# A change to a kernel

A Trainium2 kernel in Tile. Each change is traced through the code before it is run; then its result is given, and at the end why.

## The inputs

From the reference program:

~~~python
kernel_name = 'mk_gps_d1_gnn_r16_c44b5e'
~~~

The reference program's inputs, by name, type and shape:

~~~text
x: float32 [3125, 512]
src: int32 [53125]
dst: int32 [53125]
L0_gnn_Wq: float32 [2, 512, 512]
L0_gnn_bq: float32 [2, 512]
L0_gnn_Wk: float32 [2, 512, 512]
L0_gnn_Wv: float32 [2, 512, 512]
L0_gnn_Wo: float32 [2, 512, 512]
L0_gnn_bo: float32 [2, 512]
L0_gnn_W1: float32 [2, 128, 512]
L0_gnn_b1: float32 [2, 128]
L0_gnn_W2: float32 [2, 512, 128]
L0_gnn_b2: float32 [2, 512]
L0_gnn_g1: float32 [2, 512]
L0_gnn_beta1: float32 [2, 512]
L0_gnn_g2: float32 [2, 512]
L0_gnn_beta2: float32 [2, 512]
L0_gnn_ln_g: float32 [512]
L0_gnn_ln_b: float32 [512]
L0_mix_Wq: float32 [512, 512]
L0_mix_bq: float32 [512]
L0_mix_Wk: float32 [512, 512]
L0_mix_bk: float32 [512]
L0_mix_Wv: float32 [512, 512]
L0_mix_bv: float32 [512]
L0_mix_Wp: float32 [512, 512]
L0_mix_bp: float32 [512]
L0_ffn_Wg: float32 [512, 8]
L0_ffn_bg: float32 [8]
L0_ffn_W1: float32 [8, 512, 128]
L0_ffn_b1: float32 [8, 128]
L0_ffn_W2: float32 [8, 128, 512]
L0_ffn_b2: float32 [8, 512]
~~~

## The kernel

This version passes the check below. Parts that the changes do not touch are left out, as marked.

~~~python
from contextlib import ExitStack
import concourse.bass as bass
import concourse.tile as tile
from concourse import mybir
from concourse._compat import with_exitstack
from concourse.masks import make_identity
F32 = mybir.dt.float32
BF16 = mybir.dt.bfloat16
I32 = mybir.dt.int32
AF = mybir.ActivationFunctionType
OP = mybir.AluOpType
AX = mybir.AxisListType
PSUM = bass.MemoryType.PSUM
N = 3125
D = 512
H = 8
DH = 64
L = 2
NP = H // 2
# ... lines 20 to 23 left out
NX = 8
FX = 128
GT = 4
P = 128
TILES = [(t, min(P, N - t * P)) for t in range((N + P - 1) // P)]
FT = len(TILES)
CAPS = [44, 26, 23, 22, 21, 20, 20, 19, 19, 18, 18, 18, 17, 17, 16, 16, 15, 15,
        15, 14, 14, 13, 12, 11, 10]
OFFS = [sum(CAPS[:t]) for t in range(FT + 1)]
SLOTS = OFFS[FT]
MAXB = 26
DEGS = 64
ACT_CHUNKS = (1, 3, 4)
G = 2
LANES = ((5, 5), (4, 6))
PAD = 64
EP, EQ = 125, 425
FGROUPS = [(t, min(GT, FT - t)) for t in range(0, FT, GT)]
# ... lines 42 to 47 stand in the diff
NG = len(GROUPS)
CHUNKS = [(c, min(512, N - c)) for c in range(0, N, 512)]
EC = NE // R
EG = 4
ZF = 1910
TAB = 128 * 40 * ZF
assert NT * R == N and EC * R == NE and N * N + EG * R <= TAB and N * N + EG * R < 2**24
LAYER_COLS = 29
BQ, BO, B2, G1, BE1, G2, BE2, B1 = 0, 4, 8, 12, 16, 20, 24, 28
XB1 = LAYER_COLS * L
NCOLS = XB1 + NX
ROW_BQ, ROW_BK, ROW_BV, ROW_BP, ROW_G, ROW_B = range(6)
def rows_by_partition(ap, r0, n):
    return bass.AP(tensor=ap.tensor, offset=ap.offset + r0 * ap.shape[-1],
                   ap=[[0, n], [1, ap.shape[-1]]])
# ... lines 63 to 69 stand in the diff
    make_identity(nc, ident)
    epst = const.tile([128, 1], F32, name="epst")
    nc.vector.memset(epst, EPS)
    colt = const.tile([128, NCOLS], F32, name="colt")
    nc.scalar.dma_start(colt, cols)
    rec = const.tile([P, FT, 4], I32, name="rec")
    unfit = const.tile([1, 1], I32, name="unfit")
    srcp = tc.dram_tile([NE + PAD, 1], I32, name="srcp")
    recd = tc.dram_tile([FT * P, 4], I32, name="recd")
    base = tc.dram_tile([N, D], F32, name="base")
    zd = tc.dram_tile([N, D], F32, name="zd")
    ztd = tc.dram_tile([FT, 128, NP, P], F32, name="ztd")
    xb = tc.dram_tile([N, D], F32, name="xb")
    kvd = [tc.dram_tile([N, 2 * D], F32, name=f"kvd{l}") for l in range(L)]
    wqo = [const.tile([128, NP, D], F32, name=name) for name in ("wq", "wo")]
    idx = const.tile([P, SLOTS], I32, name="idx")
    mask = const.tile([P, SLOTS], BF16, name="mask")
    def apart(instructions, why):
        for i, a in enumerate(instructions):
            for o in instructions[:i]:
                tc.declare_no_dep(a.ins, o.ins, reason=why)
    def order_nodes(sp, pp):
        di = sp.tile([EP, EQ + 1], I32, name="di")
        nc.vector.memset(di[:, EQ:], 2 ** 20)
        nc.sync.dma_start(di[:EP - 1, :], bass.AP(tensor=dst.tensor, offset=dst.offset,
                                                  ap=[[EQ, EP - 1], [1, EQ + 1]]))
        nc.sync.dma_start(di[EP - 1:EP, :EQ], dst[(EP - 1) * EQ:].rearrange("(o c) -> o c", o=1))
        zero = sp.tile([1, PAD], I32, name="zero")
# ... lines 98 to 101 left out
        iota = sp.tile([P, P], F32, name="iota")
        nc.gpsimd.iota(iota, pattern=[[1, P]], base=0, channel_multiplier=0,
                       allow_small_or_imprecise_dtypes=True)
        iob = sp.tile([P, P], BF16, name="iob")
        nc.vector.tensor_copy(iob, iota)
        ones = sp.tile([P, P], F32, name="ones")
        nc.vector.memset(ones, 1.0)
        upper = sp.tile([P, P], F32, name="upper")
        nc.gpsimd.affine_select(out=upper, in_=ones, compare_op=OP.is_gt, fill=0.0, base=0,
                                pattern=[[1, P]], channel_multiplier=-1)
# ... lines 112 to 114 left out
        nc.vector.tensor_copy(upb, upper)
        yield
# ... lines 117 to 121 left out
        nc.vector.tensor_tensor(worse[:EP], df[:, :EQ], df[:, 1:], OP.is_gt)
        nc.vector.tensor_reduce(bad[:EP, 0:1], worse[:EP], AX.X, OP.max)
        LOW, HIGH = 64, 2 * FT
        part = sp.tile([EP, 2, EQ], I32, name="part")
        nc.vector.tensor_scalar(part[:, 0, :], di[:, :EQ], LOW - 1, None, op0=OP.bitwise_and)
        nc.vector.tensor_scalar(part[:, 1, :], di[:, :EQ], 6, None, op0=OP.logical_shift_right)
        pb = sp.tile([EP, 2, EQ], BF16, name="pb")
        nc.vector.tensor_copy(pb, part)
        yield
        deg_p = pp.tile([P, 512], F32, name="set_p", bufs=1)
        EB = 17
        for c0 in range(0, EQ, EB):
            hot = []
            for i, w in ((0, LOW), (1, HIGH)):
                hot.append(sp.tile([EP, EB, w], BF16, name=f"hot{i}", bufs=2))
                nc.vector.tensor_tensor(
                    hot[i], pb[:, i, c0:c0 + EB, None].to_broadcast([EP, EB, w]),
                    iob[:EP, None, :w].to_broadcast([EP, EB, w]), OP.is_equal)
            for c in range(EB):
                nc.tensor.matmul(deg_p[:LOW, :HIGH], lhsT=hot[0][:, c, :], rhs=hot[1][:, c, :],
                                 start=(c0 + c == 0), stop=(c0 + c == EQ - 1))
            yield
# ... lines 144 to 157 left out
            a = sp.tile(shape, dt, name="sums", tag="sums" + tag, bufs=3)
# ... lines 159 to 162 left out
                b = sp.tile(shape, dt, name="sums", tag="sums" + tag, bufs=3)
# ... lines 164 to 167 left out
        ahead = sums_before(deg, [P, FT], F32, "ah")
# ... lines 169 to 172 left out
        nc.gpsimd.iota(own, pattern=[[P, FT], [0, 4]], base=0, channel_multiplier=1)
# ... lines 174 to 185 left out
        more = sp.tile([P, DEGS], F32, name="more")
# ... lines 187 to 190 left out
        place = sp.tile([P, FT], F32, name="place")
        for t0 in range(0, FT, 8):
# ... lines 193 to 209 left out
        placei = sp.tile([P, FT], I32, name="placei")
        nc.vector.tensor_copy(placei, place)
        puts = []
# ... lines 213 to 222 left out
        nc.gpsimd.iota(slot, pattern=[[1, max(CAPS)]], base=0, channel_multiplier=0,
                       allow_small_or_imprecise_dtypes=True)
        gets = []
        for t in range(FT):
            sl = slice(OFFS[t], OFFS[t + 1])
            gets.append(nc.gpsimd.indirect_dma_start(
                out=idx[:, sl], out_offset=None, in_=srcp[:, :],
                in_offset=bass.IndirectOffsetOnAxis(ap=rec[:, t, 1:2], axis=0)))
# ... lines 231 to 246 left out
    nodes = [(t, n, slice(t * P, t * P + n)) for t, n in TILES]
    norms = {0: 3, 3: 9, 9: 17, 17: FT}
    with tc.tile_pool(name="set", bufs=1) as sp, \
            tc.tile_pool(name="set_p", bufs=1, space=PSUM) as qp, \
            tc.tile_pool(name="front", bufs=2) as mx, \
            tc.tile_pool(name="front_p", bufs=2, space=PSUM) as mp:
        steps = order_nodes(sp, qp)
        ordered = []
        def step(k=1):
            for _ in range(k):
                if not ordered and next(steps) == "flag":
                    ordered.append(True)
# ... lines 259 to 263 left out
        for node in nodes[:9]:
            load(*node)
# ... lines 266 to 270 left out
        for i, r in enumerate((ROW_BP, ROW_B)):
            nc.scalar.dma_start(rowb[:, i, :], rows_by_partition(rows, r, P))
        nc.gpsimd.tensor_add(rowb[:, 0, :], rowb[:, 0, :], rowb[:, 1, :])
        xT = [mx.tile([128, NP, P], F32, name=f"xT{t}", bufs=1) for t in range(FT)]
        def normed(t0, t1):
            mv = mx.tile([P, 9, 2], F32, name="mv")
            nc.vector.memset(mv, 1.0)
            for t, n, rs in nodes[t0:t1]:
# ... lines 279 to 287 left out
            for t, n, rs in nodes[t0:t1]:
                z = mx.tile([P, D], F32, name="z", bufs=3)
                nc.vector.tensor_scalar(z[:n], xr[t][:n], mv[:n, t - t0, 0:1],
                                        inv[:n, t - t0:t - t0 + 1], op0=OP.subtract, op1=OP.mult)
                nc.sync.dma_start(zd[rs, :], z[:n])
                ps = mp.tile([128, 512], F32, name="tr")
                for c in range(NP):
                    nc.tensor.transpose(ps[:, c * n:(c + 1) * n], z[:n, c * 128:(c + 1) * 128],
                                        ident[:n, :n])
                nc.scalar.copy(xT[t][:, :, :n], ps[:, :NP * n].rearrange("p (c r) -> p c r", c=NP))
                nc.sync.dma_start(ztd[t, :, :, :n], xT[t][:, :, :n])
                xo = mx.tile([P, D], F32, name="xo")
                nc.gpsimd.tensor_add(xo[:n], xr.pop(t)[:n], rowb[:n, 0, :])
                nc.sync.dma_start(xb[rs, :], xo[:n])
        for t, n, rs in nodes:
# ... lines 303 to 305 left out
            for i, name in enumerate("kv"):
# ... lines 307 to 310 left out
                nc.scalar.copy(kv[:n, (1 - i) * D:(2 - i) * D], ps[:n])
            nc.sync.dma_start(kvd[0][rs, :], kv[:n])
            step(3)
        for _ in steps:
            pass
    def layer_weights(l):
        for o, w in zip(wqo, (gnn_wq, gnn_wo)):
            nc.sync.dma_start(o, w[l].rearrange("(c p) m -> p c m", p=128))
    layer_weights(0)
    args = dict(rows=rows, gnn_wq=gnn_wq, gnn_wk=gnn_wk, gnn_wv=gnn_wv, gnn_wo=gnn_wo,
                gnn_w1=gnn_w1, gnn_w2=gnn_w2, mix_wq=mix_wq, mix_wk=mix_wk, mix_wv=mix_wv,
                mix_wp=mix_wp, wg=wg, bg=bg, w1=w1, w2=w2, b2=b2, out=out,
# ... lines 323 to 329 stand in the diff
class Groups:
    def __init__(self, tiles):
        self.tiles = tiles
    def __getitem__(self, key):
        p, c, s = key
        g = s.start // (GT * P)
        return self.tiles[g][p, c, s.start - g * GT * P:s.stop - g * GT * P]
# ... lines 337 to 343 stand in the diff
    main = ctx.enter_context(tc.tile_pool(name="main", bufs=1, reuse_waits="tile"))
    xmid = [tc.dram_tile([len(FGROUPS), 128, NP, GT * P], F32, name=f"xmid{l}") for l in range(L)]
    xin = tc.dram_tile([len(FGROUPS), 128, NP, GT * P], F32, name="xin")
    ctxt = main.tile([128, NP, 130], F32, name="ctxt")
    one = main.tile([3, P], BF16, name="one")
    nc.vector.memset(one, 1.0)
    nc.vector.memset(ctxt, 0.0)
    mixb = main.tile([128, L, NP], F32, name="mixb")
    for i, r in enumerate((ROW_BK, ROW_BQ)):
        nc.sync.dma_start(mixb[:, i, :], rows[r].rearrange("(c p) -> p c", p=128))
    def col(l, what, c=0):
        i = l * LAYER_COLS + what + c
        return colt[:, i:i + 1]
    def apart(instructions, why):
        for i, a in enumerate(instructions):
# ... lines 359 to 361 left out
    def evacuate(o, i):
        turn[0] += 1
        if turn[0] % 2:
            nc.scalar.copy(o, i)
        else:
            nc.vector.tensor_copy(o, i)
    def to_features(pool, tag, o, rows_sb, n, copy=None):
        ps = pool.tile([128, 512], F32, name="tr", tag=tag)
        for c in range(NP):
            nc.tensor.transpose(ps[:, c * n:(c + 1) * n], rows_sb[:n, c * 128:(c + 1) * 128],
                                ident[:n, :n])
        (copy or evacuate)(o, ps[:, :NP * n].rearrange("p (c r) -> p c r", c=NP))
# ... lines 374 to 384 left out
    def node(t):
        return rec[:TILES[t][1], t, 0:1]
    def keys_and_values(l, fx, xT, ws):
        puts = []
        with tc.tile_pool(name="kv", bufs=3, reuse_waits="tile") as kp, \
                tc.tile_pool(name="kv_p", bufs=2, space=PSUM, reuse_waits="tile") as pp:
            for t, n in [TILES[t0 + i] for t0, k in (FGROUPS[g] for g in FORDER) for i in range(k)]:
                if t % GT == 0:
                    gs = slice(t * P, min(N, (t + GT) * P))
                    nc.sync.dma_start(xin[t // GT, :, :, :gs.stop - gs.start], xT[:, :, gs])
                kv = kp.tile([P, 2 * D], F32, name="kv")
                for i, name in enumerate("kv"):
# ... lines 397 to 402 left out
                    else:
                        nc.scalar.copy(kv[:n, D:], ps[:n])
                puts.append(nc.gpsimd.indirect_dma_start(
                    out=kvd[l][:, :], out_offset=bass.IndirectOffsetOnAxis(ap=node(t), axis=0),
                    in_=kv[:n], in_offset=None))
        apart(puts, "rows of distinct nodes")
    def attention(l, stats, wq, wo, mixw):
        with tc.tile_pool(name="att", bufs=1, reuse_waits="tile") as ap, \
                tc.tile_pool(name="att_p", bufs=1, space=PSUM, reuse_waits="tile") as pp:
# ... lines 412 to 425 left out
                ps = pp.tile([P, 512], F32, name="tr")
# ... lines 427 to 433 left out
            def places(t):
# ... lines 435 to 442 left out
                if not l:
                    z = ap.tile([P, D], F32, name="part")
                    nc.gpsimd.indirect_dma_start(
                        out=z[:n], out_offset=None, in_=zd[:, :],
                        in_offset=bass.IndirectOffsetOnAxis(ap=node(t), axis=0))
# ... lines 448 to 463 left out
            class Block:
# ... lines 465 to 470 left out
                def scores(self, i):
# ... lines 472 to 478 left out
                    for k in range(g):
                        o = OFFS[self.t] + self.j0 + j + k
                        gets.append(nc.gpsimd.indirect_dma_start(
                            out=kv[:n, k, :], out_offset=None, in_=kvd[l][:, :],
                            in_offset=bass.IndirectOffsetOnAxis(ap=idx[:n, o:o + 1], axis=0)))
# ... lines 484 to 500 left out
                def weights(self):
                    n, w = self.n, self.w
                    sc = self.sc[:n, :, :w]
                    s = ap.tile([P, H], F32, name="s", bufs=3)
                    nc.vector.tensor_reduce(s[:n], sc, AX.X, OP.add)
                    if self.whole:
                        inverse_sum(s, n)
                        nc.vector.tensor_mul(sc, sc, s[:n, :, None].to_broadcast([n, H, w]))
                    self.s = s
# ... lines 510 to 522 left out
                def add_up(self, i):
# ... lines 524 to 527 left out
                    for k in range(g):
                        first, last = j + k == 0, j + k == self.w - 1
# ... lines 530 to 545 left out
            def together(a, b, o):
# ... lines 547 to 558 left out
                part = ap.tile([P, D], F32, name="part")
# ... lines 560 to 593 left out
            def weight(name, w):
# ... lines 595 to 605 left out
            def exponentials(o, ps, n):
                oh = o[:n].rearrange("p (h d) -> p h d", h=H)
                ph = ps[:n].rearrange("p (h d) -> p h d", h=H)
# ... lines 609 to 630 left out
            def contexts(t):
# ... lines 632 to 656 left out
                elif t == FT // 2:
                    rowv.append(ap.tile([P, D], F32, name="a"))
# ... lines 659 to 669 left out
            def mixed(t):
# ... lines 671 to 693 left out
                for b in range(2):
                    ph = po[:n, b, :260].rearrange("p (h d) -> p h d", h=4)
# ... lines 696 to 702 left out
                ps = pp.tile([128, 512], F32, name="tr")
# ... lines 704 to 728 left out
            steps, done, taken = beside(), 0, 0
            number = FT * each
# ... lines 731 to 740 left out
            for t, j0, w in todo + [(None, 0, 0)]:
# ... lines 742 to 746 left out
                for i in range(max(k, kb)):
# ... lines 748 to 755 left out
                    while (taken - each) * chunks < (number - each) * done and taken < number:
                        next(steps)
# ... lines 758 to 764 left out
                for _ in ending:
                    pass
                if before:
                    held.append(before)
                    if sum(b.w for b in held) == CAPS[before.t]:
# ... lines 770 to 774 left out
            for _ in ending:
                pass
            assert next(steps, None) is None and taken == number
            return xg
    def batch_norm(pool, xT, stats, l, g, be, tag):
# ... lines 780 to 789 left out
        for gi in FORDER:
            t0, k = FGROUPS[gi]
            for c in range(NP):
                xs = xT[:, c, t0 * P:min(N, (t0 + k) * P)]
# ... lines 794 to 796 left out
                else:
                    nc.vector.tensor_scalar(xs, xs, scale[:, c:c + 1], shift[:, c:c + 1],
                                            op0=OP.mult, op1=OP.add)
    def after_attention(l, fp, xT, stats, wa, wb):
        with tc.tile_pool(name="ff_p", bufs=3, space=PSUM, reuse_waits="tile") as pp:
            batch_norm(fp, xT, stats, l, G1, BE1, "a")
            stats = fp.tile([128, NP, len(FGROUPS), 6], F32, name="stats2")
            for i in FORDER:
                t0, k = FGROUPS[i]
                gs = slice(t0 * P, min(N, (t0 + k) * P))
                w = gs.stop - gs.start
                ph = pp.tile([FX, 512], F32, name="ph", bufs=2)
                for c in range(NP):
                    nc.tensor.matmul(ph[:, :w], lhsT=wa[:, c, :], rhs=xT[:, c, gs],
                                     start=(c == 0), stop=(c == NP - 1))
                hT = fp.tile([FX, GT * P], F32, name="hT", bufs=2)
                nc.scalar.activation(hT[:, :w], ph[:, :w], AF.Relu, bias=col(l, B1))
                for c in range(NP):
                    ps = pp.tile([128, 512], F32, name="ps")
                    nc.tensor.matmul(ps[:, :w], lhsT=wb[:, c * 128:(c + 1) * 128],
                                     rhs=hT[:, :w], start=True, stop=True)
                    nc.vector.scalar_tensor_tensor(xT[:, c, gs], ps[:, :w], col(l, B2, c),
                                                   xT[:, c, gs], op0=OP.add, op1=OP.add)
                    nc.vector.bn_stats(stats[:, c, i, :], xT[:, c, gs])
            batch_norm(fp, xT, stats, l, G2, BE2, "b")
    def load_experts(fp):
        w1t = fp.tile([128, NX, NP, FX], F32, name="w1t")
        w2t = fp.tile([FX, NX, D], F32, name="w2t")
        for e in range(NX):
            nc.sync.dma_start(w1t[:, e], w1[e].rearrange("(c p) f -> p c f", p=128))
            nc.sync.dma_start(w2t[:, e, :], w2[e])
        b2t = fp.tile([NX, D], F32, name="b2t")
        nc.sync.dma_start(b2t, b2)
        wgt = fp.tile([128, NP, NX], F32, name="wgt")
        nc.sync.dma_start(wgt, wg.rearrange("(c p) e -> p c e", p=128))
        bgt = fp.tile([P, NX], F32, name="bgt")
# ... lines 833 to 849 stand in the diff
                for i, (t, n) in enumerate(tiles):
                    ps = pp.tile([P, 512], F32, name="ps", tag="tr")
                    for c in range(NP):
                        nc.tensor.transpose(ps[:n, c * 128:(c + 1) * 128],
                                            xT[:, c, t * P:t * P + n], ident)
                    nc.scalar.copy(yall[:n, t, :], ps[:n])
                    row_stats(fp, yall[:n, t, :], mv[:n, i, :])
                yield
                inv = fp.tile([P, GT], F32, name="sd_y", bufs=2)
                nc.scalar.activation(inv, mv[:, :, 1], AF.Sqrt, bias=epst)
                nc.vector.reciprocal(inv, inv)
                for i, (t, n) in enumerate(tiles):
                    bt = fp.tile([P, D], F32, name="bt", bufs=4)
                    bx = fp.tile([P, D], F32, name="bx", bufs=3)
                    for o, held_in in ((bt, base), (bx, xb)):
                        nc.gpsimd.indirect_dma_start(
                            out=o[:n], out_offset=None, in_=held_in[:, :],
                            in_offset=bass.IndirectOffsetOnAxis(ap=node(t), axis=0))
                    nc.gpsimd.tensor_add(bt[:n], bt[:n], bx[:n])
                    y = yall[:n, t, :]
                    nc.vector.scalar_tensor_tensor(y, y, mv[:n, i, 0:1], gt[:n],
                                                   op0=OP.subtract, op1=OP.mult)
                    nc.vector.scalar_tensor_tensor(y, y, inv[:n, i:i + 1], bt[:n],
                                                   op0=OP.mult, op1=OP.add)
                    row_stats(fp, y, mv2[:n, i, :])
                yield
                sd = fp.tile([P, GT], F32, name="sd_z", bufs=2)
                nc.scalar.activation(sd, mv2[:, :, 1], AF.Sqrt, bias=epst)
                nc.vector.reciprocal(sd, sd)
                for i, (t, n) in enumerate(tiles):
# ... lines 880 to 885 stand in the diff
                        nc.tensor.matmul(pg[:n], lhsT=xT[:, c, t * P:t * P + n], rhs=wgt[:, c, :],
# ... lines 887 to 935 stand in the diff
                        py = pp.tile([P, 512], F32, name="py", bufs=3)
                        nc.tensor.matmul(py[:n], lhsT=hT[:, i * P:i * P + n], rhs=w2t[:, e, :],
# ... lines 938 to 955 stand in the diff
        stats = main.tile([128, NP, len(FGROUPS), 6], F32, name=f"stats{l}")
        wa = main.tile([128, NP, FX], F32, name="wa")
        wb = main.tile([FX, D], F32, name="wb")
        nc.sync.dma_start(wa, gnn_w1[l].rearrange("(c p) m -> p c m", p=128))
        nc.sync.dma_start(wb, gnn_w2[l])
        stay = attention(l, stats, *wqo, mixw)
        held.close()
        if l + 1 < L:
            mp = held.enter_context(tc.tile_pool(name="mixw", bufs=1, reuse_waits="tile"))
            mixw = [mp.tile([128, NP, D], F32, name=name) for name in ("wmq", "wmp")]
        with tc.tile_pool(name=f"x{l}", bufs=1, reuse_waits="tile") as fx:
            parts = [stay[g] if g in STAY else fx.tile([128, NP, GT * P], F32, name=f"xT{g}")
                     for g in range(len(FGROUPS))]
            xT = Groups(parts)
            for gi, (t0, k) in enumerate(FGROUPS):
                if gi not in STAY:
                    nc.gpsimd.dma_start(parts[gi], xmid[l][gi])
            if l + 1 < L:
# ... lines 974 to 978 left out
                for o, w in zip(mixw, (mix_wq, mix_wp)):
# ... lines 980 to 986 left out
            else:
                last(xT, *experts)
@with_exitstack
def dense_layers(ctx: ExitStack, tc: tile.TileContext, x, src, dst, rows,
                 gnn_wq, gnn_wk, gnn_wv, gnn_wo, gnn_w1, gnn_w2,
                 mix_wq, mix_wk, mix_wv, mix_wp, wg, bg, w1, w2, b2, out,
                 ident, epst, colt):
    nc = tc.nc
    sync_dep = mybir.DependencyInfo(mybir.DependencyClass.Sync, mybir.DependencyReason.DATA)
    idr = ident[:R, :R]
    const = ctx.enter_context(tc.tile_pool(name="dense", bufs=1))
    xT = const.tile([128, NP, N], F32, name="xT")
# ... lines 999 to 1001 left out
    table = tc.dram_tile([TAB, 1], F32, name="table")
    logs = tc.dram_tile([N, N], F32, name="logs")
    base = tc.dram_tile([N, D], F32, name="base")
    aggd = tc.dram_tile([N, D], F32, name="aggd")
# ... lines 1006 to 1009 left out
    def evacuate(o, i):
        turn[0] += 1
        if turn[0] % 2:
            nc.scalar.copy(o, i)
        else:
            nc.vector.tensor_copy(o, i)
    def to_features(pool, tag, o, rows_sb):
        ps = pool.tile([128, 512], F32, name="tr", tag=tag)
        for c in range(NP):
            nc.tensor.transpose(ps[:, c * R:(c + 1) * R], rows_sb[:, c * 128:(c + 1) * 128], idr)
        evacuate(o, ps[:, :NP * R].rearrange("p (c r) -> p c r", c=NP))
# ... lines 1021 to 1030 left out
    adj = tc.alloc_tile_pool(name="adj", bufs=1)
# ... lines 1032 to 1044 left out
    nc.vector.scalar_tensor_tensor(key, key, float(N), sf, op0=OP.mult, op1=OP.add)
# ... lines 1046 to 1049 left out
    nc.gpsimd.affine_select(out=lower, in_=lower, compare_op=OP.is_ge, fill=0.0, base=-1,
                            pattern=[[-1, R]], channel_multiplier=1)
    spare = adj.tile([R, EC], F32, name="spare")
    nc.gpsimd.iota(spare, pattern=[[0, EC]], base=N * N, channel_multiplier=1,
                   allow_small_or_imprecise_dtypes=True)
# ... lines 1055 to 1058 left out
    idx = adj.tile([R, EC], I32, name="idx")
    before = []
    with tc.tile_pool(name="adj_w", bufs=3) as wk, \
            tc.tile_pool(name="adj_p", bufs=4, space=PSUM) as pp:
        for c0 in range(0, EC, EG):
# ... lines 1064 to 1085 left out
            for g in range(n):
# ... lines 1087 to 1092 left out
                for o in before:
                    tc.add_manual_dep(st.ins, o.ins.name, sync_dep, reason="cells of the group before")
                now.append(st)
            before = now
    with tc.tile_pool(name="mix_w", bufs=1) as mw:
# ... lines 1098 to 1116 left out
        with tc.tile_pool(name="mix", bufs=1) as mx:
# ... lines 1118 to 1158 left out
            with tc.tile_pool(name="mo_p", bufs=2, space=PSUM) as mp:
                for t in range(NT):
# ... lines 1161 to 1170 left out
                    for b in range(2):
                        ph = po[:, b, :260].rearrange("p (h d) -> p h d", h=4)
# ... lines 1173 to 1202 left out
    def attention(l):
        with tc.tile_pool(name="att", bufs=1) as ap, \
                tc.tile_pool(name="att_p", bufs=2, space=PSUM) as pp:
            for pr in range(NP):
# ... lines 1207 to 1235 left out
                def gather(t, P, s):
                    av = pp.tile([R, 2, DH], F32, name="av")
                    held = []
                    def transposes(h, t0, n):
                        pt = pp.tile([R, 512], F32, name="pt")
# ... lines 1241 to 1246 left out
                    def sums():
# ... lines 1248 to 1267 left out
                later = []
# ... lines 1269 to 1279 left out
                    P = [ap.tile([R, N], F32, name=f"P{h}", tag="P", bufs=4) for h in range(2)]
# ... lines 1281 to 1316 left out
        for t0, n in GROUPS:
# ... lines 1318 to 1325 left out
    def after_attention(l):
        with tc.tile_pool(name="ff", bufs=1) as fp, \
                tc.tile_pool(name="ff_p", bufs=3, space=PSUM) as pp:
# ... lines 1329 to 1352 left out
            for i, (t0, n) in enumerate(GROUPS):
                gs = slice(t0 * R, (t0 + n) * R)
                ph = pp.tile([FX, 512], F32, name="ph", bufs=2)
# ... lines 1356 to 1358 left out
                hT = fp.tile([FX, GT * R], F32, name="hT", bufs=2)
# ... lines 1360 to 1371 left out
    with tc.tile_pool(name="fin", bufs=1) as fp:
        w1t = fp.tile([128, NX, NP, FX], F32, name="w1t")
        w2t = fp.tile([FX, NX, D], F32, name="w2t")
# ... lines 1375 to 1377 left out
        b2t = fp.tile([NX, D], F32, name="b2t")
        nc.scalar.dma_start(b2t, b2)
        wgt = fp.tile([128, NP, NX], F32, name="wgt")
        nc.scalar.dma_start(wgt, wg.rearrange("(c p) e -> p c e", p=128))
        bgt = fp.tile([R, NX], F32, name="bgt")
        nc.scalar.dma_start(bgt, rows_by_partition(bg, 0, R))
        gt = fp.tile([R, D], F32, name="gt")
        nc.scalar.dma_start(gt, rows_by_partition(rows, ROW_G, R))
        yall = fp.tile([R, NT, D], F32, name="yall")
        mv = fp.tile([R, NT, 2], F32, name="mv1")
        mv2 = fp.tile([R, NT, 2], F32, name="mv2")
        prob = fp.tile([R, NT, NX], F32, name="prob")
        combT = fp.tile([NX, N], F32, name="combT")
        with tc.tile_pool(name="fin_p", bufs=4, space=PSUM) as pp:
# ... lines 1392 to 1407 left out
            for t in range(NT):
# ... lines 1409 to 1412 left out
                pg = pp.tile([R, NX], F32, name="pg", bufs=2)
# ... lines 1414 to 1416 left out
                nc.vector.tensor_add(prob[:, t, :], pg, bgt)
            m = fp.tile([R, NT], F32, name="pm")
            wide = [R, NT, NX]
            nc.vector.tensor_reduce(m, prob, AX.X, OP.max)
            nc.vector.tensor_sub(prob, prob, m[:, :, None].to_broadcast(wide))
            nc.scalar.activation(prob, prob, AF.Exp)
            nc.vector.tensor_reduce(m, prob, AX.X, OP.add)
            nc.vector.reciprocal(m, m)
            nc.vector.tensor_mul(prob, prob, m[:, :, None].to_broadcast(wide))
            rank = fp.tile(wide, F32, name="rank")
            nc.vector.memset(rank, 0.0)
            for e in range(NX):
                more = fp.tile(wide, F32, name="more", bufs=2)
                pe = prob[:, :, e:e + 1]
                nc.vector.tensor_tensor(more[:, :, :e + 1], pe.to_broadcast([R, NT, e + 1]),
                                        prob[:, :, :e + 1], OP.is_gt)
                if e + 1 < NX:
                    nc.vector.tensor_tensor(more[:, :, e + 1:], pe.to_broadcast([R, NT, NX - 1 - e]),
                                            prob[:, :, e + 1:], OP.is_ge)
                nc.vector.tensor_add(rank, rank, more)
            nc.vector.scalar_tensor_tensor(prob, rank, 1.5, prob, op0=OP.is_lt, op1=OP.mult)
            for t in range(NT):
                pc = pp.tile([NX, R], F32, name="pc", bufs=2)
                nc.tensor.transpose(pc, prob[:, t, :], idr)
                evacuate(combT[:, t * R:(t + 1) * R], pc)
        with tc.tile_pool(name="exp_p", bufs=2, space=PSUM) as pp:
            for t0, n in GROUPS:
                gs = slice(t0 * R, (t0 + n) * R)
                for j in range(n):
                    t = t0 + j
                    pb = pp.tile([R, 512], F32, name="pb")
                    nc.tensor.matmul(pb, lhsT=combT[:, t * R:(t + 1) * R], rhs=b2t,
                                     start=True, stop=True)
                    nc.vector.tensor_add(yall[:, t, :], yall[:, t, :], pb)
                for e in range(NX):
                    ph = pp.tile([FX, 512], F32, name="ph", bufs=3)
                    for c in range(NP):
                        nc.tensor.matmul(ph[:, :n * R], lhsT=w1t[:, e, c, :], rhs=xT[:, c, gs],
                                         start=(c == 0), stop=(c == NP - 1))
                    hT = fp.tile([FX, GT * R], F32, name="hT", bufs=3)
                    nc.scalar.activation(hT[:, :n * R], ph[:, :n * R], AF.Gelu_apprx_tanh,
                                         bias=colt[:, XB1 + e:XB1 + e + 1])
                    for j in range(n):
                        t = t0 + j
                        py = pp.tile([R, 512], F32, name="py", bufs=3)
                        nc.tensor.matmul(py, lhsT=hT[:, j * R:(j + 1) * R], rhs=w2t[:, e, :],
                                         start=True, stop=True)
                        nc.vector.scalar_tensor_tensor(yall[:, t, :], py, prob[:, t, e:e + 1],
                                                       yall[:, t, :], op0=OP.mult, op1=OP.add)
                for j in range(n):
                    t = t0 + j
                    load_rows(out[t * R:(t + 1) * R, :], yall[:, t, :])
# ... lines 1469 to 1471 left out
def kernel(**inputs):
# ... lines 1473 to 1478 left out
    parts = []
    for l in range(L):
        parts += [_columns(g(n)[l]) for n in ("bq", "bo", "b2", "g1", "beta1", "g2", "beta2", "b1")]
    parts.append(_columns(a["L0_ffn_b1"]))
    arrays = {
        "x": a["x"], "src": a["src"], "dst": a["dst"],
        "cols": np.concatenate(parts, axis=1),
        "rows": np.stack([a["L0_mix_bq"], a["L0_mix_bk"], a["L0_mix_bv"], a["L0_mix_bp"],
                          g("ln_g"), g("ln_b")]),
    }
    for n in ("Wq", "Wk", "Wv", "Wo", "W1", "W2"):
        arrays["gnn_" + n.lower()] = g(n).transpose(0, 2, 1)
    for n in ("Wq", "Wk", "Wv", "Wp"):
# ... lines 1492 to 1498 stand in the diff
    for n, v in arrays.items():
        v = np.ascontiguousarray(v)
        given[f"in_{n}"] = v
        args[n] = nc.dram_tensor(f"in_{n}", v.shape, mybir.dt.from_np(v.dtype),
                                 kind="ExternalInput").ap()
    args["out"] = nc.dram_tensor("out_0", (N, D), F32, kind="ExternalOutput").ap()
    with tile.TileContext(nc) as tc:
        gps_layer(tc, **args)
    r = run_bass_kernel_spmd(nc, [given], core_ids=[0])
    return r.results[0]["out_0"]
~~~

## The check

Each version is built for the chip and then run in the instruction-level simulator with its race detector on. The run must end, and the outputs must be finite and agree with the reference within bounds. A version can fail by a data race, a semaphore race, a deadlock, NaN or inf, wrong values, a read of memory that it has not written, or a refusal by the build. The simulator fills memory that was never written with NaN and refuses most reads of bytes that still belong to an earlier tile. Tile gives a tile its slot at its first write; tiles of one tag take their slots in the order in which the code first writes them, while other ready work may be reordered; a deadlock over slots is found when the kernel is built.

## Change 1, to the kernel above

~~~diff
--- before.py
+++ after.py
@@ -42,6 +42,10 @@
 STAY = [len(FGROUPS) - 2, len(FGROUPS) - 1]
 FORDER = STAY + [g for g in range(len(FGROUPS)) if g not in STAY]
 assert FT == 25 and EP * EQ == NE and max(CAPS) < min(DEGS, PAD) and len(CAPS) == FT
+ALL_EXPERTS = [FGROUPS[STAY[0]], FGROUPS[4]]
+LISTED = [t for g in FGROUPS if g not in ALL_EXPERTS for t in TILES[g[0]:g[0] + g[1]]]
+NL = len(LISTED)
+PARTS = (2 * sum(n for _, n in LISTED) + NX * (P - 1)) // P
 R = 125
 NT = N // R
 GROUPS = [(t, min(GT, NT - t)) for t in range(0, NT, GT)]
@@ -63,7 +67,7 @@
 @with_exitstack
 def gps_layer(ctx: ExitStack, tc: tile.TileContext, x, src, dst, cols, rows,
               gnn_wq, gnn_wk, gnn_wv, gnn_wo, gnn_w1, gnn_w2,
-              mix_wq, mix_wk, mix_wv, mix_wp, wg, bg, w1, w2, b2, out):
+              mix_wq, mix_wk, mix_wv, mix_wp, wg, bg, w1, b1, w2, b2, out):
     nc = tc.nc
     const = ctx.enter_context(tc.tile_pool(name="const", bufs=1))
     ident = const.tile([128, 128], F32, name="ident")
@@ -323,7 +327,7 @@
                 ident=ident, epst=epst, colt=colt)
     flag = nc.values_load(unfit[0:1, 0:1], min_val=0, max_val=2 * P)
     with tc.If(flag < 1) as fits:
-        listed_layers(tc, cols=cols, rec=rec, idx=idx, mask=mask, kvd=kvd, zd=zd, ztd=ztd, xb=xb,
+        listed_layers(tc, cols=cols, b1=b1, rec=rec, idx=idx, mask=mask, kvd=kvd, zd=zd, ztd=ztd, xb=xb,
                       base=base, wqo=wqo, layer_weights=layer_weights, **args)
     with fits.Else():
         dense_layers(tc, x=x, src=src, dst=dst, **args)
@@ -337,7 +341,7 @@
 @with_exitstack
 def listed_layers(ctx: ExitStack, tc: tile.TileContext, rows,
                   gnn_wq, gnn_wk, gnn_wv, gnn_wo, gnn_w1, gnn_w2,
-                  mix_wq, mix_wk, mix_wv, mix_wp, wg, bg, w1, w2, b2, out,
+                  mix_wq, mix_wk, mix_wv, mix_wp, wg, bg, w1, b1, w2, b2, out,
                   ident, epst, colt, cols, rec, idx, mask, kvd, zd, ztd, xb, base,
                   wqo, layer_weights):
     nc = tc.nc
@@ -833,17 +837,43 @@
         nc.sync.dma_start(bgt, rows_by_partition(bg, 0, P))
         gt = fp.tile([P, D], F32, name="gt")
         nc.sync.dma_start(gt, rows_by_partition(rows, ROW_G, P))
-        return w1t, w2t, b2t, wgt, bgt, gt
-    def last(xT, w1t, w2t, b2t, wgt, bgt, gt):
+        b1t = fp.tile([1, NX, FX], F32, name="b1t")
+        nc.sync.dma_start(b1t, b1.rearrange("(o e) f -> o e f", o=1))
+        return w1t, w2t, b2t, wgt, bgt, gt, b1t
+    def last(xT, w1t, w2t, b2t, wgt, bgt, gt, b1t):
         with tc.tile_pool(name="fin", bufs=1, reuse_waits="tile") as fp, \
                 tc.tile_pool(name="fin_p", bufs=2, space=PSUM, reuse_waits="tile") as pp:
             yall = fp.tile([P, FT, D], F32, name="yall")
-            puts, gated = [], {}
+            zld = tc.dram_tile([(NL - 1) * P + LISTED[-1][1], D], F32, name="zld")
+            yld = tc.dram_tile([PARTS * P, D], F32, name="yld")
+            lprob = fp.tile([P, NL, NX], F32, name="lprob")
+            lrank = fp.tile([P, NL, NX], F32, name="lrank")
+            iota = fp.tile([P, P], F32, name="iota")
+            nc.gpsimd.iota(iota, pattern=[[1, P]], base=0, channel_multiplier=0,
+                           allow_small_or_imprecise_dtypes=True)
+            ones = fp.tile([P, P], F32, name="ones")
+            nc.vector.memset(ones, 1.0)
+            upper = fp.tile([P, P], F32, name="upper")
+            nc.gpsimd.affine_select(out=upper, in_=ones, compare_op=OP.is_gt, fill=0.0, base=0,
+                                    pattern=[[1, P]], channel_multiplier=-1)
+            number = fp.tile([P, NL], F32, name="number")
+            nc.gpsimd.iota(number, pattern=[[P, NL]], base=0, channel_multiplier=1,
+                           allow_small_or_imprecise_dtypes=True)
+            steps = fp.tile([P, NL], F32, name="steps")
+            nc.gpsimd.iota(steps, pattern=[[P, NL]], base=0, channel_multiplier=0,
+                           allow_small_or_imprecise_dtypes=True)
+            puts = []
             def gates(t0, k):
                 tiles = TILES[t0:t0 + k]
+                listed = tiles[0] in LISTED
                 mv = fp.tile([P, GT, 2], F32, name="mv1", bufs=2)
                 mv2 = fp.tile([P, GT, 2], F32, name="mv2", bufs=2)
-                prob = fp.tile([P, GT, NX], F32, name="prob", bufs=3)
+                if listed:
+                    u0 = LISTED.index(tiles[0])
+                    prob, rank = lprob[:, u0:u0 + k, :], lrank[:, u0:u0 + k, :]
+                else:
+                    prob = fp.tile([P, GT, NX], F32, name="prob", bufs=2)
+                    rank = fp.tile([P, GT, NX], F32, name="rank")
                 nc.vector.memset(mv, 1.0)
                 nc.vector.memset(mv2, 1.0)
                 nc.vector.memset(prob, 0.0)
@@ -880,6 +910,9 @@
                     z = fp.tile([P, D], F32, name="z", bufs=3)
                     nc.vector.tensor_scalar(z[:n], yall[:n, t, :], mv2[:n, i, 0:1], sd[:n, i:i + 1],
                                             op0=OP.subtract, op1=OP.mult)
+                    if listed:
+                        r = (u0 + i) * P
+                        nc.sync.dma_start(zld[r:r + n, :], z[:n])
                     to_features(pp, "tr", xT[:, :, t * P:t * P + n], z, n)
                     pg = pp.tile([P, NX], F32, name="pg", bufs=1)
                     for c in range(NP):
@@ -887,49 +920,53 @@
                                          start=(c == 0), stop=(c == NP - 1))
                     nc.vector.tensor_add(prob[:n, i, :], pg[:n], bgt[:n])
                 yield
+                prob, rank = prob[:, :k, :], rank[:, :k, :]
                 m = fp.tile([P, GT], F32, name="pm", bufs=2)
-                wide = [P, GT, NX]
+                m = m[:, :k]
+                wide = [P, k, NX]
                 nc.vector.tensor_reduce(m, prob, AX.X, OP.max)
                 nc.vector.tensor_sub(prob, prob, m[:, :, None].to_broadcast(wide))
                 nc.scalar.activation(prob, prob, AF.Exp)
                 nc.vector.tensor_reduce(m, prob, AX.X, OP.add)
                 nc.vector.reciprocal(m, m)
                 nc.vector.tensor_mul(prob, prob, m[:, :, None].to_broadcast(wide))
-                rank = fp.tile(wide, F32, name="rank", bufs=2)
                 nc.vector.memset(rank, 0.0)
                 for e in range(NX):
-                    more = fp.tile(wide, F32, name="more", bufs=2)
+                    more = fp.tile([P, GT, NX], F32, name="more", bufs=2)
                     pe = prob[:, :, e:e + 1]
-                    nc.vector.tensor_tensor(more[:, :, :e + 1], pe.to_broadcast([P, GT, e + 1]),
+                    nc.vector.tensor_tensor(more[:, :k, :e + 1], pe.to_broadcast([P, k, e + 1]),
                                             prob[:, :, :e + 1], OP.is_gt)
                     if e + 1 < NX:
-                        nc.vector.tensor_tensor(more[:, :, e + 1:], pe.to_broadcast([P, GT, NX - 1 - e]),
+                        nc.vector.tensor_tensor(more[:, :k, e + 1:], pe.to_broadcast([P, k, NX - 1 - e]),
                                                 prob[:, :, e + 1:], OP.is_ge)
-                    nc.vector.tensor_add(rank, rank, more)
+                    nc.vector.tensor_add(rank, rank, more[:, :k, :])
                 nc.vector.scalar_tensor_tensor(prob, rank, 1.5, prob, op0=OP.is_lt, op1=OP.mult)
                 yield
-                combT = fp.tile([NX, GT * P], F32, name="combT", bufs=2)
+                combT = fp.tile([NX, GT * P], F32, name="combT")
                 pc = pp.tile([NX, 512], F32, name="pc", tag="pg", bufs=1)
                 for i, (t, n) in enumerate(tiles):
                     nc.tensor.transpose(pc[:, i * P:i * P + n], prob[:n, i, :], ident[:n, :n])
                 w = (k - 1) * P + tiles[-1][1]
                 nc.vector.tensor_copy(combT[:, :w], pc[:, :w])
-                gated[t0] = prob, combT
-            def expert_sums(t0, k, ahead):
-                prob, combT = gated.pop(t0)
-                gs = slice(t0 * P, min(N, (t0 + k) * P))
-                w = gs.stop - gs.start
-                for i, (t, n) in enumerate(TILES[t0:t0 + k]):
+                for i, (t, n) in enumerate(tiles):
                     pb = pp.tile([P, 512], F32, name="pb", tag="py", bufs=3)
                     nc.tensor.matmul(pb[:n], lhsT=combT[:, i * P:i * P + n], rhs=b2t,
                                      start=True, stop=True)
                     nc.vector.tensor_add(yall[:n, t, :], yall[:n, t, :], pb[:n])
+                yield prob
+            def put(t, n):
+                puts.append(nc.gpsimd.indirect_dma_start(
+                    out=out, out_offset=bass.IndirectOffsetOnAxis(ap=node(t), axis=0),
+                    in_=yall[:n, t, :], in_offset=None))
+            def all_experts(t0, k, prob):
+                gs = slice(t0 * P, min(N, (t0 + k) * P))
+                w = gs.stop - gs.start
                 for e in range(NX):
                     ph = pp.tile([FX, 512], F32, name="ph", bufs=2)
                     for c in range(NP):
                         nc.tensor.matmul(ph[:, :w], lhsT=w1t[:, e, c, :], rhs=xT[:, c, gs],
                                          start=(c == 0), stop=(c == NP - 1))
-                    hT = fp.tile([FX, GT * P], F32, name="hT", bufs=3)
+                    hT = fp.tile([FX, GT * P], F32, name="hT", bufs=2)
                     nc.scalar.activation(hT[:, :w], ph[:, :w], AF.Gelu_apprx_tanh,
                                          bias=colt[:, XB1 + e:XB1 + e + 1])
                     for i, (t, n) in enumerate(TILES[t0:t0 + k]):
@@ -938,18 +975,145 @@
                                          start=True, stop=True)
                         nc.vector.scalar_tensor_tensor(yall[:n, t, :], py[:n], prob[:n, i, e:e + 1],
                                                        yall[:n, t, :], op0=OP.mult, op1=OP.add)
-                    next(ahead, None)
-                for _ in ahead:
+                    yield
+                for t, n in TILES[t0:t0 + k]:
+                    put(t, n)
+            def lists():
+                wide = [P, NL, NX]
+                room = xT.tiles[3].rearrange("p c r -> p (c r)")
+                rooms = [room[:, i * NL * NX:(i + 1) * NL * NX] for i in range(8)]
+                chosen, both, sumsr, pickedr = [
+                    [r.rearrange("p (u e) -> p u e", e=NX) for r in rooms[a:b]]
+                    for a, b in ((0, 2), (2, 3), (3, 5), (5, 7))]
+                both = both[0]
+                end = LISTED[-1][1]
+                void = fp.tile([P, 1], F32, name="void")
+                nc.vector.memset(void, float(2 * NX))
+                nc.vector.memset(void[:end], 0.0)
+                nc.vector.tensor_scalar(lrank[:, NL - 1, :], lrank[:, NL - 1, :], void, None, op0=OP.add)
+                nc.vector.tensor_scalar(both, lrank, 1.5, None, op0=OP.is_lt)
+                nc.vector.tensor_scalar(chosen[0], lrank, 0.5, None, op0=OP.is_lt)
+                nc.vector.tensor_sub(chosen[1], both, chosen[0])
+                sums, s = both, 1
+                while s < NL:
+                    b = sumsr[s.bit_length() % 2]
+                    nc.vector.tensor_copy(b[:, :s], sums[:, :s])
+                    nc.vector.tensor_add(b[:, s:], sums[:, s:], sums[:, :NL - s])
+                    sums, s = b, 2 * s
+                pn = pp.tile([P, 2, NX], F32, name="pn", tag="pg", bufs=1)
+                for i, m in enumerate((upper, ones)):
+                    nc.tensor.matmul(pn[:, i, :], lhsT=m, rhs=sums[:, NL - 1, :], start=True, stop=True)
+                full = rooms[7].rearrange("p (e u) -> p e u", e=NX)
+                nc.vector.tensor_tensor(full, pn[:, 1, :, None].to_broadcast([P, NX, NL]),
+                                        steps[:, None, :].to_broadcast([P, NX, NL]), OP.is_gt)
+                parts = fp.tile([P, NX], F32, name="parts")
+                nc.vector.tensor_reduce(parts, full, AX.X, OP.add)
+                ahead = fp.tile([P, NX], F32, name="ahead")
+                nc.vector.memset(ahead, 0.0)
+                for e in range(NX - 1):
+                    nc.vector.tensor_add(ahead[:, e + 1:e + 2], ahead[:, e:e + 1], parts[:, e:e + 1])
+                start = fp.tile([P, NX], F32, name="start")
+                nc.vector.scalar_tensor_tensor(start, ahead, float(P), pn[:, 0, :],
+                                               op0=OP.mult, op1=OP.add)
+                nc.vector.tensor_add(both, sums, start[:, None, :].to_broadcast(wide))
+                place = fp.tile([P, NL, 2], F32, name="place")
+                weight = fp.tile([P, NL, 2], F32, name="weight")
+                for o, values in ((place, both), (weight, lprob)):
+                    for i in range(2):
+                        t1 = pickedr[i]
+                        nc.vector.tensor_mul(t1, chosen[i], values)
+                        nc.vector.tensor_reduce(o[:, :, i], t1, AX.X, OP.add)
+                nc.vector.tensor_scalar(place, place, -1.0, None, op0=OP.add)
+                placei = fp.tile([P, NL, 2], I32, name="placei")
+                nc.vector.tensor_copy(placei, place)
+                digit = fp.tile([P, 2, NL, 2], I32, name="digit")
+                nc.vector.tensor_scalar(digit[:, 0], placei, P - 1, None, op0=OP.bitwise_and)
+                nc.vector.tensor_scalar(digit[:, 1], placei, 7, None, op0=OP.logical_shift_right)
+                digf = fp.tile([P, 2, 2 * NL], F32, name="digf")
+                nc.vector.tensor_copy(digf, digit.rearrange("p d u i -> p d (u i)"))
+                room = xT.tiles[2].rearrange("p c r -> p (c r)")
+                hot = room[:, 4 * P:4 * P + 2 * NL * PARTS].rearrange("p (j q) -> p j q", q=PARTS)
+                nc.vector.tensor_tensor(hot, digf[:, 1, :, None].to_broadcast([P, 2 * NL, PARTS]),
+                                        iota[:, None, :PARTS].to_broadcast([P, 2 * NL, PARTS]),
+                                        OP.is_equal)
+                pw = pp.tile([P, PARTS], F32, name="pw", tag="pg", bufs=1)
+                for j in range(2 * NL):
+                    low = room[:, j % 4 * P:(j % 4 + 1) * P]
+                    nc.vector.tensor_scalar(low, iota, digf[:, 0, j:j + 1], number[:, j // 2:j // 2 + 1],
+                                            op0=OP.is_equal, op1=OP.mult)
+                    nc.tensor.matmul(pw, lhsT=low, rhs=hot[:, j, :], start=(j == 0),
+                                     stop=(j == 2 * NL - 1))
+                which = fp.tile([P, PARTS], I32, name="which")
+                nc.vector.tensor_copy(which, pw)
+                later = fp.tile([1, PARTS, NX - 1], F32, name="later")
+                nc.vector.tensor_tensor(later, iota[:1, :PARTS, None].to_broadcast([1, PARTS, NX - 1]),
+                                        ahead[:1, None, 1:].to_broadcast([1, PARTS, NX - 1]), OP.is_ge)
+                expert = fp.tile([1, PARTS], F32, name="expert")
+                nc.vector.tensor_reduce(expert, later, AX.X, OP.add)
+                experti = fp.tile([1, PARTS], I32, name="experti")
+                nc.vector.tensor_copy(experti, expert)
+                return placei, weight, which, experti
+            def one_expert(part, e, which):
+                x1 = xT.tiles[0][:, part % 4, :]
+                nc.gpsimd.indirect_dma_start(
+                    out=x1, out_offset=None, in_=zld[:, :],
+                    in_offset=bass.IndirectOffsetOnAxis(ap=which[:, part:part + 1], axis=0))
+                x1T = xT.tiles[1][:, :, part % 4 * P:(part % 4 + 1) * P]
+                to_features(pp, "tr", x1T, x1, P, nc.scalar.copy)
+                ph = pp.tile([P, FX], F32, name="ph1", tag="ph", bufs=2)
+                for c in range(NP):
+                    nc.tensor.matmul(ph, lhsT=x1T[:, c, :], rhs=w1t[:, bass.ds(e, 1), c, :],
+                                     start=(c == 0), stop=False)
+                nc.tensor.matmul(ph, lhsT=ones[0:1, :], rhs=b1t[0:1, bass.ds(e, 1), :],
+                                 start=False, stop=True)
+                h0 = 8 * NL * NX + part % 2 * 2 * P
+                h1, h1T = (xT.tiles[3].rearrange("p c r -> p (c r)")[:, h:h + P]
+                           for h in (h0, h0 + P))
+                nc.scalar.activation(h1, ph, AF.Gelu_apprx_tanh)
+                pt = pp.tile([FX, P], F32, name="pt", tag="pg", bufs=1)
+                nc.tensor.transpose(pt, h1, ident)
+                nc.vector.tensor_copy(h1T, pt)
+                py = pp.tile([P, 512], F32, name="py", bufs=3)
+                nc.tensor.matmul(py, lhsT=h1T, rhs=w2t[:, bass.ds(e, 1), :], start=True, stop=True)
+                y1 = fp.tile([P, D], F32, name="y1", tag="z", bufs=3)
+                nc.vector.tensor_copy(y1, py)
+                nc.sync.dma_start(yld[part * P:(part + 1) * P, :], y1)
+            def weights(g):
+                for prob in gates(*g):
                     pass
-                for t, n in TILES[t0:t0 + k]:
-                    puts.append(nc.gpsimd.indirect_dma_start(
-                        out=out, out_offset=bass.IndirectOffsetOnAxis(ap=node(t), axis=0),
-                        in_=yall[:n, t, :], in_offset=None))
-            groups = FGROUPS[-1:] + [FGROUPS[g] for g in FORDER if g != len(FGROUPS) - 1]
-            for _ in gates(*groups[0]):
+                return prob
+            work = all_experts(*ALL_EXPERTS[0], weights(ALL_EXPERTS[0]))
+            ready = 0
+            for g in FGROUPS:
+                if g not in ALL_EXPERTS:
+                    for _ in gates(*g):
+                        ready += 1
+                        if ready % 3 == 0:
+                            next(work, None)
+            for _ in work:
                 pass
-            for i, g in enumerate(groups):
-                expert_sums(*g, gates(*groups[i + 1]) if i + 1 < len(groups) else iter(()))
+            placei, weight, which, experti = lists()
+            work = all_experts(*ALL_EXPERTS[1], weights(ALL_EXPERTS[1]))
+            for _ in range(3):
+                next(work)
+            RB = 8
+            for p0 in range(0, PARTS, RB):
+                es = nc.values_load_multi_w_load_instructions(
+                    experti[0:1, p0:p0 + RB], engines=[mybir.EngineType.PE], min_val=0, max_val=NX - 1,
+                    skip_runtime_bounds_check_because="a count of seven comparisons")[1]
+                for i, e in enumerate(es):
+                    one_expert(p0 + i, e, which)
+            for _ in work:
+                pass
+            for u, (t, n) in enumerate(LISTED):
+                for i in range(2):
+                    y1 = xT.tiles[3][:, (2 * u + i) % 4, :]
+                    nc.gpsimd.indirect_dma_start(
+                        out=y1[:n], out_offset=None, in_=yld[:, :],
+                        in_offset=bass.IndirectOffsetOnAxis(ap=placei[:n, u, i:i + 1], axis=0))
+                    nc.vector.scalar_tensor_tensor(yall[:n, t, :], y1[:n], weight[:n, u, i:i + 1],
+                                                   yall[:n, t, :], op0=OP.mult, op1=OP.add)
+                put(t, n)
             apart(puts, "rows of distinct nodes")
     mixw, held = None, ExitStack()
     for l in range(L):
@@ -1492,7 +1656,7 @@
         arrays["mix_" + n.lower()] = a["L0_mix_" + n].T
     arrays["wg"] = a["L0_ffn_Wg"]
     arrays["bg"] = a["L0_ffn_bg"].reshape(1, NX)
-    for n in ("W1", "W2", "b2"):
+    for n in ("W1", "b1", "W2", "b2"):
         arrays[n.lower()] = a["L0_ffn_" + n]
     nc = bacc.Bacc("TRN2", target_bir_lowering=False, num_devices=1)
     given, args = {}, {}
~~~

### Trace

**Step 1. The diff, hunk by hunk.**
- Constants: `ALL_EXPERTS`, `LISTED`, `NL`, `PARTS`.
- Signatures and host: `b1` becomes an input, handed to `listed_layers` only.
- `load_experts`: a `[1, NX, FX]` tile `b1t`, 4096 bytes, seventh in the tuple.
- `last`: DRAM tiles `zld`, `yld`; SBUF `lprob`, `lrank`, `iota`, `ones`, `upper`, `number`, `steps`.
- `gates`: `prob`, `rank` become slices for listed groups; `z` also goes to `zld`; width is `k`; `combT` has one buffer; the `b2` product moves in; it yields `prob`.
- `all_experts`: `hT` has two buffers, and each expert ends in a `yield`.
- `lists`: positions, inverse list `which`, expert per part; scratch in `xT.tiles[2]` and `[3]`; PSUM tag `pg`.
- `one_expert`: gather, two matmul stages with a register index, store to `yld`.
- The driver and the final gathers.

**Step 2. Constants.** `FGROUPS` is (0,4), (4,4), (8,4), (12,4), (16,4), (20,4), (24,1). `STAY[0]` is 5, so all-expert groups are (20,4) and (16,4). `LISTED` holds tiles 0 to 15 and 24, so `NL`=17 and the last n is 3125-3072=53. Pairs number 2·2101=4202. `PARTS`=(4202+1016)//128=40. Eight ceilings of c/128 sum to at most that floor, so 40 parts always suffice, and `yld` has 5120 rows.

**Step 3. Are all rows of `zld` written?** Rows are `(u0 + i) * P`, with u0 = 0, 4, 8, 12, 16. The last write covers 2048 to 2100 and the tile has 2101 rows. `number` is 128u+p, at most 2100 on valid rows. Empty entries of `which` are 0, a written row.

**Step 4. Short group k=1.** `lprob[:, 16:17, :]` has one tile; `m[:, :k]`, `wide` and `more[:, :k...]` agree. `memset(prob, 0.0)` fills partitions 53 to 127, so the softmax there is finite. `lrank` is written whole by its memset and additions.

**Step 5. Do padded rows enter the counts?** `void` is 16 everywhere, then 0 on `[:53]`, and is added to `lrank[:, 16, :]`. Ranks there reach at least 16, so `both` and `chosen` are zero. Ties elsewhere: `is_gt` for earlier and `is_ge` for later indices give distinct ranks, hence exactly one first and one second.

**Step 6. Prefix sum.** s=1 writes `sumsr[1]`, s=2 `[0]`, s=4 `[1]`, s=8 `[0]`, s=16 `[1]`; no step writes the buffer it reads. At s=16, `sums[:, :1]` is added to element 16. `upper` is 1 where column exceeds partition, so `pn[:, 0]` counts earlier partitions and `pn[:, 1]` is the total. Both groups start in one bank. A second `first_mm` clears bits and not data by the Trainium skill's PSUM page, and each group is a single matmul, so the first result stays.

**Step 7. Positions.** `steps` is 0, 128, ..., 2048; a total of at most 2101 exceeds at most 17 of them, so `parts` is the ceiling. `place` is 128·ahead + earlier partitions + inclusive prefix - 1: unique and below 5120. Padded rows get -1. Their high digit is far above 39, or negative under another shift, so `hot` is zero there. Valid digits split at 7 bits.

**Step 8. Scratch bounds.** A tile has 4·512=2048 floats per partition. Eight rooms of 136 end at 1088, and `h1`, `h1T` end at 1088+256+256=1600. `low` uses 0 to 511 and `hot` ends at 512+34·40=1872. Could a listed group still need tiles 0 to 3? `all_experts` reads `xT` only for groups 5 and 4, and `lists()` comes after every listed `gates`.

**Step 9. Inverse list.** j=0: u=0, first choice, start true. j=17: `number[:, 8]`, `low` slot 1, whose earlier matmul read is tracked through the tile. j=33: `number[:, 16]`, stop true. Each (low, high) cell receives at most one nonzero product, so `which` is a row number. `pw` keeps the one `pg` bank until `which` is copied; no other `pg` tile is first written between.

**Step 10. Experts per part.** `later` counts `ahead[1..7] <= part`, giving 0 to 7, inside `max_val=NX - 1`. Five loads of eight cover 40. `w1t[:, bass.ds(e, 1), c, :]` is [128,1,128] against an output [128,128]; `w2t[:, bass.ds(e, 1), :]` is [128,1,512] against [128,512]. Element counts agree. The register form on PE is supported by no printed line, so this remains a build risk. The bias product has K=1 from partition 0 on both operands, closes the group opened at c=0, and is then passed through Gelu.

**Step 11. PSUM banks and slots.** `tr` 2, `pg` 1, `py` 3, `ph` 2 make eight banks; `ph1`, `pn`, `pw`, `pt`, `pb` share those tags. Could `combT` with one buffer block? Its `pb` matmuls are emitted before the last yield, so it frees before the next group. Plain `prob` with two buffers serves exactly two calls. `y1` under tag `z` is freed by its store.

**Step 12. SBUF bytes.** Visible const 20416 (with `wq`, `wo` 16384), main 7808, experts 41120, two staying tiles 16384, five `fx` tiles 40960. `fin`: `yall` 51200, `bt` 8192, `bx` 6144, `z` 6144, `hT` 4096, `combT` 2048, later 1120, the remaining small tiles 5440, together 84384. The sum is 211072 against 208 KiB = 212992, leaving 1920. `row_stats` and lines 974 to 986 are left out; whether the pool of `after_attention` is still open there is unseen. The visible total fits, narrowly.

**Step 13. Final combination.** `yld` is written in all 40 blocks, and the gathers from `yld[:, :]` conflict with those stores, so Tile orders them. For u=16 only `placei[:53]` is read, never the -1 rows. `tiles[3][:, (2u+i)%4, :]` overlaps `h1`, `h1T`, within one tracked tile. `weight` multiplies the first and second probabilities, equal to the earlier masked sum; `b2` was added in `gates`. `apart` removes dependencies only among `puts`, each group's tiles being put once: 4+4+17=25, to distinct nodes.

**Step 14. Weighing.** No race, unwritten read or wrong index followed. The riskiest new access is the `yld` gather by `placei`, closed by the bound of 40 parts and the full store loop. What remains is a refusal by the build, over the narrow space or the register-indexed matmul operands. The forecast is a pass.

Verdict before the run: it passes the check (chance of passing: 72 in 100).

### Result

The version passed the check.

## Why change 1 passed

A near version was refused by the build:

~~~text
ValueError: Not enough space for pool "fin" with 122.09375 kb per partition, max_allocated=0 in MemoryType.SB. There was 84.125 kb per partition left
  Pool allocated at kernel.py:844
  line 1664, in kernel: gps_layer(tc, **args)
~~~

From that version to this one (the hunks that bear on the fault; one other is left out):

~~~diff
--- before.py
+++ after.py
@@ -943,5 +943,5 @@
                 nc.vector.scalar_tensor_tensor(prob, rank, 1.5, prob, op0=OP.is_lt, op1=OP.mult)
                 yield
-                combT = fp.tile([NX, GT * P], F32, name="combT", bufs=2)
+                combT = fp.tile([NX, GT * P], F32, name="combT")
                 pc = pp.tile([NX, 512], F32, name="pc", tag="pg", bufs=1)
                 for i, (t, n) in enumerate(tiles):
@@ -981,6 +981,10 @@
             def lists():
                 wide = [P, NL, NX]
-                chosen = [fp.tile(wide, F32, name=f"chosen{i}") for i in range(2)]
-                both = fp.tile(wide, F32, name="both")
+                room = xT.tiles[3].rearrange("p c r -> p (c r)")
+                rooms = [room[:, i * NL * NX:(i + 1) * NL * NX] for i in range(8)]
+                chosen, both, sumsr, pickedr = [
+                    [r.rearrange("p (u e) -> p u e", e=NX) for r in rooms[a:b]]
+                    for a, b in ((0, 2), (2, 3), (3, 5), (5, 7))]
+                both = both[0]
                 end = LISTED[-1][1]
                 void = fp.tile([P, 1], F32, name="void")
@@ -993,5 +997,5 @@
                 sums, s = both, 1
                 while s < NL:
-                    b = fp.tile(wide, F32, name="sums", bufs=2)
+                    b = sumsr[s.bit_length() % 2]
                     nc.vector.tensor_copy(b[:, :s], sums[:, :s])
                     nc.vector.tensor_add(b[:, s:], sums[:, s:], sums[:, :NL - s])
@@ -1000,5 +1004,5 @@
                 for i, m in enumerate((upper, ones)):
                     nc.tensor.matmul(pn[:, i, :], lhsT=m, rhs=sums[:, NL - 1, :], start=True, stop=True)
-                full = fp.tile([P, NX, NL], F32, name="full")
+                full = rooms[7].rearrange("p (e u) -> p e u", e=NX)
                 nc.vector.tensor_tensor(full, pn[:, 1, :, None].to_broadcast([P, NX, NL]),
                                         steps[:, None, :].to_broadcast([P, NX, NL]), OP.is_gt)
@@ -1017,5 +1021,5 @@
                 for o, values in ((place, both), (weight, lprob)):
                     for i in range(2):
-                        t1 = fp.tile(wide, F32, name="picked", bufs=2)
+                        t1 = pickedr[i]
                         nc.vector.tensor_mul(t1, chosen[i], values)
                         nc.vector.tensor_reduce(o[:, :, i], t1, AX.X, OP.add)
@@ -1028,5 +1032,6 @@
                 digf = fp.tile([P, 2, 2 * NL], F32, name="digf")
                 nc.vector.tensor_copy(digf, digit.rearrange("p d u i -> p d (u i)"))
-                hot = fp.tile([P, 2 * NL, PARTS], F32, name="hot")
+                room = xT.tiles[2].rearrange("p c r -> p (c r)")
+                hot = room[:, 4 * P:4 * P + 2 * NL * PARTS].rearrange("p (j q) -> p j q", q=PARTS)
                 nc.vector.tensor_tensor(hot, digf[:, 1, :, None].to_broadcast([P, 2 * NL, PARTS]),
                                         iota[:, None, :PARTS].to_broadcast([P, 2 * NL, PARTS]),
@@ -1034,5 +1039,5 @@
                 pw = pp.tile([P, PARTS], F32, name="pw", tag="pg", bufs=1)
                 for j in range(2 * NL):
-                    low = fp.tile([P, P], F32, name="low", bufs=4)
+                    low = room[:, j % 4 * P:(j % 4 + 1) * P]
                     nc.vector.tensor_scalar(low, iota, digf[:, 0, j:j + 1], number[:, j // 2:j // 2 + 1],
                                             op0=OP.is_equal, op1=OP.mult)
@@ -1050,9 +1055,9 @@
                 return placei, weight, which, experti
             def one_expert(part, e, which):
-                x1 = fp.tile([P, D], F32, name="x1", bufs=3)
+                x1 = xT.tiles[0][:, part % 4, :]
                 nc.gpsimd.indirect_dma_start(
                     out=x1, out_offset=None, in_=zld[:, :],
                     in_offset=bass.IndirectOffsetOnAxis(ap=which[:, part:part + 1], axis=0))
-                x1T = fp.tile([128, NP, P], F32, name="x1T", bufs=2)
+                x1T = xT.tiles[1][:, :, part % 4 * P:(part % 4 + 1) * P]
                 to_features(pp, "tr", x1T, x1, P, nc.scalar.copy)
                 ph = pp.tile([P, FX], F32, name="ph1", tag="ph", bufs=2)
@@ -1062,13 +1067,14 @@
                 nc.tensor.matmul(ph, lhsT=ones[0:1, :], rhs=b1t[0:1, bass.ds(e, 1), :],
                                  start=False, stop=True)
-                h1 = fp.tile([P, FX], F32, name="h1", bufs=2)
+                h0 = 8 * NL * NX + part % 2 * 2 * P
+                h1, h1T = (xT.tiles[3].rearrange("p c r -> p (c r)")[:, h:h + P]
+                           for h in (h0, h0 + P))
                 nc.scalar.activation(h1, ph, AF.Gelu_apprx_tanh)
                 pt = pp.tile([FX, P], F32, name="pt", tag="pg", bufs=1)
                 nc.tensor.transpose(pt, h1, ident)
-                h1T = fp.tile([FX, P], F32, name="h1T", bufs=2)
                 nc.vector.tensor_copy(h1T, pt)
                 py = pp.tile([P, 512], F32, name="py", bufs=3)
                 nc.tensor.matmul(py, lhsT=h1T, rhs=w2t[:, bass.ds(e, 1), :], start=True, stop=True)
-                y1 = fp.tile([P, D], F32, name="y1", bufs=3)
+                y1 = fp.tile([P, D], F32, name="y1", tag="z", bufs=3)
                 nc.vector.tensor_copy(y1, py)
                 nc.sync.dma_start(yld[part * P:(part + 1) * P, :], y1)
@@ -1102,5 +1108,5 @@
             for u, (t, n) in enumerate(LISTED):
                 for i in range(2):
-                    y1 = fp.tile([P, D], F32, name="got", bufs=4)
+                    y1 = xT.tiles[3][:, (2 * u + i) % 4, :]
                     nc.gpsimd.indirect_dma_start(
                         out=y1[:n], out_offset=None, in_=yld[:, :],
~~~

The risk was per-partition space. The message gives the rule: pool "fin" asked for 122.09375 kb where 84.125 kb (86144 bytes) was left.

The differing lines remove these bytes:
- `combT` 2048
- `chosen` and `both` 1632
- `sums` 1088
- `full` 544
- `picked` 1088
- `hot` 5440
- `low` 2048
- `x1` 6144
- `x1T` 4096
- `h1` and `h1T` 2048
- `y1` 6144, now under `tag="z"`
- `got` 8192

That is 40512 bytes. From 125024 it leaves 84512, so 1632 are spare.

The scratch now lives in `xT.tiles[0]` to `[3]`. This is sound because `lists()` runs after every listed `gates`, and the remaining `all_experts` reads tile 4 of `xT`. Inside tile 3, the rooms end at float 1088 and `h1T` at 1600 of 2048. In tile 2, `hot` starts at `4 * P`, behind the four `low` slots, and ends at 1872. `combT` can have one buffer, since its `pb` matmuls are emitted in the same step of `gates`. `zld` is a DRAM tile and takes no SBUF. Its 2101 rows match exactly the rows stored.

On a chip. No chip run of this version is shown, and a pass in the simulator leaves that open.

The trace in hindsight. Step 12 decided it, with step 8 for the reused tiles. Step 12's "leaving 1920" is false: 86144 - 84512 leaves 1632. Its "together 84384" is 128 short of the 84512 that the message and the removed tiles imply; `row_stats`, left out, likely holds the difference. The other 160 bytes of the 288 between 1920 and 1632 lie outside `fin`, in what step 12 counted for the other pools or in its limit of 208 KiB. That step rested on left-out lines, as it said.

The pass settles that the space fits. It also settles step 10's doubt: the build took `bass.ds(e, 1)` on PE for `w1t`, `b1t` and `w2t`, and the simulator gave right values.

To carry over. When a change adds a pool's worth of scratch near the SBUF limit, sum the tiles in bytes times their buffers. Where scratch is moved into a dead tile, check its offsets and that every earlier reader of that tile comes before.
